# Whole kernel, first version: graph attention with residual and layer norm, on raw engine blocks with hand-written semaphores, a factored-softmax fast path and a general path

A Trainium2 kernel in raw Bass, reviewed for correctness before it was run.

## The reference

~~~python
import numpy as np
import jax
import jax.numpy as jnp
def _softmax(x, axis=-1):
    return jax.nn.softmax(x, axis=axis)
def _gelu(x):
    return jax.nn.gelu(x, approximate=True)
def _silu(x):
    return jax.nn.silu(x)
def _sigmoid(x):
    return jax.nn.sigmoid(x)
def _layernorm(x, axis=-1, eps=1e-5):
    m = jnp.mean(x, axis=axis, keepdims=True)
    v = jnp.var(x, axis=axis, keepdims=True)
    return (x - m) / jnp.sqrt(v + eps)
def _scatter_add(tgt, idx, src, axis=0):
    return tgt.at[idx].add(src)
def _segment_sum(src, seg, n):
    return jax.ops.segment_sum(src, seg, n)
kernel_name = 'mk_adj_resnorm_d1_adj_256_132656'
def setup_inputs(seed: int = 0):
    np.random.seed(seed)
    _w = jnp.asarray
    def _rec_inputs():
        import jax
        import jax.numpy as jnp
        _gk = jax.random.key(seed)
        x = -0.0005207 + 1.001 * jax.random.normal(jax.random.fold_in(_gk, 1), (8192, 256), jnp.float32)
        _w = (1.0 + jnp.arange(8192, dtype=jnp.float32)) ** -0.5
        _w = _w / _w.mean()
        _pij = jnp.clip(0.000488281 * _w[:, None] * _w[None, :], 0.0, 1.0)
        _a = jax.random.uniform(jax.random.fold_in(_gk, 2), (8192, 8192)) < _pij
        adj = _a.astype(jnp.int32)
        return x, adj
    x, adj = _rec_inputs()
    def _L0_gnn_setup():
        import jax, jax.numpy as jnp
        import numpy as np
        N, IN_DIM, OUT_DIM = (8192, 256, 256)
        NEG_INF = -1000000000.0
        key = jax.random.key(seed)
        k1, k2, k3, k4 = jax.random.split(key, 4)
        X = jax.random.normal(k1, (N, IN_DIM), dtype=jnp.float32)
        A = jax.random.randint(k2, (N, N), 0, 2).astype(jnp.int32)
        W_fc = jax.random.normal(k3, (IN_DIM, OUT_DIM), dtype=jnp.float32) * (1.0 / np.sqrt(IN_DIM))
        b_fc = jnp.zeros((OUT_DIM,), dtype=jnp.float32)
        w_att = jax.random.normal(k4, (2 * OUT_DIM,), dtype=jnp.float32) * (1.0 / np.sqrt(2 * OUT_DIM))
        b_att = jnp.zeros((), dtype=jnp.float32)
        return {'X': X, 'A': A, 'W_fc': W_fc, 'b_fc': b_fc, 'w_att': w_att, 'b_att': b_att}
    _L0_gnn_all = _L0_gnn_setup()
    _L0_gnn_in = {k: v for k, v in _L0_gnn_all.items() if k in ('W_fc', 'b_fc', 'w_att', 'b_att', )}
    del _L0_gnn_all
    return {
        "x": x,
        "adj": adj,
        "L0_gnn_W_fc": _L0_gnn_in["W_fc"],
        "L0_gnn_b_fc": _L0_gnn_in["b_fc"],
        "L0_gnn_w_att": _L0_gnn_in["w_att"],
        "L0_gnn_b_att": _L0_gnn_in["b_att"],
    }
def reference(x, adj, L0_gnn_W_fc, L0_gnn_b_fc, L0_gnn_w_att, L0_gnn_b_att):
    import jax
    import jax.numpy as jnp
    def _L0_gnn_ref(X, A, W_fc, b_fc, w_att, b_att):
        import jax, jax.numpy as jnp
        import numpy as np
        N, IN_DIM, OUT_DIM = (8192, 256, 256)
        NEG_INF = -1000000000.0
        H = X @ W_fc + b_fc
        d = H.shape[1]
        s_src = H @ w_att[:d]
        s_dst = H @ w_att[d:]
        scores = s_src[:, None] + s_dst[None, :] + b_att
        scores = jnp.where(A > 0, scores, jnp.float32(NEG_INF))
        alpha = jax.nn.softmax(scores, axis=1)
        return alpha @ H
    x = _layernorm(x + _L0_gnn_ref(x, adj, L0_gnn_W_fc, L0_gnn_b_fc, L0_gnn_w_att, L0_gnn_b_att), axis=-1)
    return x
_drawn_inputs = setup_inputs
def setup_inputs(seed=0):
    import zlib
    import numpy as np
    out = dict(_drawn_inputs(seed))
    spreads = {'L0_gnn_b_fc': (0.0, 0.1)}
    factors = {}
    for name, (base, spread) in spreads.items():
        noise = np.random.default_rng([zlib.crc32(name.encode()), seed]).standard_normal(out[name].shape)
        drawn = base * np.exp(spread * noise) if base else spread * noise
        out[name] = jnp.asarray(drawn.astype(out[name].dtype))
    for name, factor in factors.items():
        out[name] = (out[name] * factor).astype(out[name].dtype)
    return out
~~~

## The kernel

A first version; none has passed the check yet.

The kernel computes H and both attention scores in one fp32 matmul pass. Because the source score cancels in the row softmax, it weights H by exp(s_dst − max) and multiplies by a 0/1 adjacency mask. The weighted H is split into scaled fp16 high and low halves, so the large matmuls run in fp16 at near-fp32 accuracy, while denominators accumulate on the Vector engine. Rows without neighbours receive the mean of H. A range check computed on chip selects this path, or a general masked softmax when the inputs fall outside its bounds.

~~~python
from contextlib import ExitStack
import numpy as np
import concourse.bass as bass
from concourse import mybir
F32 = mybir.dt.float32
F16 = mybir.dt.float16
I32 = mybir.dt.int32
ALU = mybir.AluOpType
ACT = mybir.ActivationFunctionType
AX = mybir.AxisListType
P = 128
N = 8192
D = 256
KH = D // P
NT = N // P
JT = 4
IT = 4
GW = IT * P
NG = NT // IT
NC = NT // JT
CW = JT * GW
XB = 8
XT = NT // XB
XW = KH * XT * P
RAW = 4
MSK = 8
XR = 3
HSHIFT = 4
SLOT = 260
C_DST, C_SRC, C_ONE = D, D + 1, D + 2
EPS = 1e-5
NEG_INF = -1.0e9
HI_SCALE = 2.0 ** 9
LO_STEP = 2.0 ** 11
RANGE_MAX = 8.0
NORM2_MAX = 63.0 ** 2
SCORE_MAX = 1.0e6
L_CHUNK, NUM_CHUNK, DEN_CHUNK, B_CHUNK, C_CHUNK = 9, 10, 5, 14, 15
V_PRE = 6
V_SETUP = 1 + IT + 1
V_CHUNK = 1 + JT + 3 + JT
V_END = 1 + IT
V_GROUP = V_SETUP + 2 * NC * V_CHUNK + V_END
def build(nc, x, xT, adjT, W, b_fc, w_att, b_att, out):
    with ExitStack() as ctx:
        def sb(name, shape, dt=F32):
            return ctx.enter_context(nc.sbuf_tensor(name, shape, dt))
        def sem(name):
            return ctx.enter_context(nc.semaphore(name))
        slots = sb("slots", [P, (NT + HSHIFT) * SLOT])
        Hx = slots[:, :].rearrange("p (t c) -> p t c", c=SLOT)
        G = slots[:, :].bitcast(F16).rearrange("p (t c) -> p t c", c=2 * SLOT)
        x_ring = sb("x_ring", [P, XR * XW])
        lo_src = x_ring[:, 0:2 * JT * D].rearrange("p (s t d) -> p s t d", s=2, t=JT)
        rows = x_ring[:, 2 * JT * D:].rearrange("p (b t d) -> p b t d", b=4, t=IT)
        num, xm, xp, y = (rows[:, b, :, :] for b in range(4))
        raw = sb("raw", [P, RAW * CW], I32)
        mask = sb("mask", [P, MSK * CW], F16)
        work = mask[:, :].bitcast(F32).rearrange("p (s w) -> p s w", w=CW)
        Wx = sb("Wx", [P, KH, D + 2])
        bx = sb("bx", [P, D + 2])
        watt = sb("watt", [P, 2 * D])
        batt = sb("batt", [P, 1])
        ones = sb("ones", [P, P])
        ident = sb("ident", [P, P])
        norm2 = sb("norm2", [P, NT])
        Hsum = sb("Hsum", [P, 2, D])
        meanH = sb("meanH", [P, D])
        part = sb("part", [P, 5])
        full = sb("full", [P, 5])
        limit = sb("limit", [P, 5])
        within = sb("within", [P, 5])
        least = sb("least", [P, 1])
        flag = sb("flag", [P, 1], I32)
        shift = sb("shift", [P, 1])
        step_bias = sb("step_bias", [P, 1])
        e = sb("e", [P, NT])
        e_hi = sb("e_hi", [P, NT])
        e_lo = sb("e_lo", [P, NT])
        den_part = sb("den_part", [P, 2, GW])
        den_sum = sb("den_sum", [P, GW])
        lo = sb("lo", [P, IT, D])
        den = sb("den", [P, IT])
        empty = sb("empty", [P, IT])
        rden = sb("rden", [P, IT])
        xg = sb("xg", [P, 2, IT, D])
        stats = sb("stats", [P, IT, 6])
        mv = sb("mv", [P, IT, 2])
        var = sb("var", [P, IT])
        rstd = sb("rstd", [P, IT])
        mhalf = sb("mhalf", [P, IT])
        outg = sb("outg", [P, 2, IT, D])
        junk = outg[:, :, :, :].rearrange("p a t d -> p (a t) d")
        square = junk[:, 6:8, :]
        banks = ctx.enter_context(nc.psum_tensor("banks", [P, 8, 512], F32))
        wx_in = sem("wx_in")
        x_in = [sem(f"x_in{i}") for i in range(XR)]
        raw_in = [sem(f"raw_in{i}") for i in range(RAW)]
        const_set = sem("const_set")
        wx_set = sem("wx_set")
        h_mm = sem("h_mm")
        h_set = sem("h_set")
        sq_set = sem("sq_set")
        hs_set = sem("hs_set")
        mean_mm = sem("mean_mm")
        mean_set = sem("mean_set")
        part_set = sem("part_set")
        full_set = sem("full_set")
        v_pre = sem("v_pre")
        e_set = sem("e_set")
        es_set = sem("es_set")
        seen = sem("seen")
        hi_set = sem("hi_set")
        losrc_set = sem("losrc_set")
        g_set = sem("g_set")
        mask_set = sem("mask_set")
        mm_done = sem("mm_done")
        den_step = sem("den_step")
        dsum_set = sem("dsum_set")
        den_mm = sem("den_mm")
        lo_set = sem("lo_set")
        num_set = sem("num_set")
        small = sem("small")
        x_load = [sem("x_load0"), sem("x_load1")]
        xm_set = sem("xm_set")
        xp_set = sem("xp_set")
        y_set = sem("y_set")
        st_set = sem("st_set")
        mv_set = sem("mv_set")
        var_set = sem("var_set")
        rstd_set = sem("rstd_set")
        out_set = sem("out_set")
        stored = [sem("stored0"), sem("stored1")]
        v_step = sem("v_step")
        src_mm = sem("src_mm")
        max_set = sem("max_set")
        p_set = sem("p_set")
        p_mm = sem("p_mm")
        x_rows = x.rearrange("(g t p) d -> g p t d", t=IT, p=P)
        out_rows = out.rearrange("(g t p) d -> g p t d", t=IT, p=P)
        def load_chunk(sp, n, slot):
            return sp.dma_start(raw[:, slot * CW:(slot + 1) * CW], adjT[n, :, :])
        def raw_slot(c):
            s = c % RAW
            return raw[:, s * CW:(s + 1) * CW]
        def mask_slot(c):
            s = c % MSK
            return mask[:, s * CW:(s + 1) * CW]
        def wait_reg(eng, semaphore, value):
            eng.wait_ge(semaphore, value)
            eng.sem_inc(seen, 1)
        block = ctx.enter_context(nc.Block())
        @block.sync
        def _(sp):
            for i in range(XR):
                sp.dma_start(x_ring[:, i * XW:(i + 1) * XW], xT[i, :, :]).then_inc(x_in[i], 16)
            for i in range(XR, XB):
                sp.wait_ge(h_mm, XT * (i - XR + 1))
                sp.dma_start(x_ring[:, (i % XR) * XW:(i % XR + 1) * XW], xT[i, :, :]).then_inc(x_in[i % XR], 16)
            for c in range(RAW):
                load_chunk(sp, c, c).then_inc(raw_in[c], 16)
            def group(q, par):
                g = 2 * q + par
                first = isinstance(q, int) and q == 0
                for c in range(NC):
                    if not (first and par == 0 and c < RAW):
                        sp.wait_ge(mask_set, NC * g + c - RAW + 1)
                        load_chunk(sp, NC * g + c, c % RAW).then_inc(raw_in[c % RAW], 16)
                    if c == 6 and not first:
                        store(q - 1, par)
                    if c == 8:
                        if not first:
                            sp.wait_ge(xp_set, IT * (g - 1))
                        sp.dma_start(xg[:, par, :, :], x_rows[g, :, :, :]).then_inc(x_load[par], 16)
            def store(q, par):
                sp.wait_ge(out_set, IT * (2 * q + par + 1))
                sp.dma_start(out_rows[2 * q + par, :, :, :], outg[:, par, :, :]).then_inc(stored[par], 16)
            def fast():
                for par in range(2):
                    group(0, par)
                with sp.Fori(1, NG // 2) as q:
                    for par in range(2):
                        group(q, par)
                for par in range(2):
                    store(NG // 2 - 1, par)
                for par in range(2):
                    sp.wait_ge(stored[par], 16 * (NG // 2))
            def general():
                with sp.Fori(0, NG) as g:
                    sp.wait_ge(v_step, g * V_GROUP)
                    sp.dma_start(xg[:, 0, :, :], x_rows[g, :, :, :]).then_inc(x_load[0], 16)
                    for s in range(2 * NC):
                        sp.wait_ge(v_step, g * V_GROUP + V_SETUP + s * V_CHUNK + 1)
                        if s < NC - RAW:
                            n = NC * g + s + RAW
                        elif s < 2 * NC - RAW:
                            n = NC * g + (s + RAW - NC)
                        else:
                            n = NC * g + NC + (s + RAW - 2 * NC)
                        load_chunk(sp, n, s % RAW).then_inc(raw_in[s % RAW], 16)
                    sp.wait_ge(v_step, (g + 1) * V_GROUP)
                    sp.dma_start(out_rows[g, :, :, :], outg[:, 0, :, :]).then_inc(stored[0], 16)
                    wait_reg(sp, stored[0], 16 * (g + 1))
                for s in range(RAW):
                    sp.wait_ge(raw_in[s], 16 * (2 * NC // RAW * NG + 1))
            sp.wait_ge(v_pre, V_PRE)
            with sp.If(sp.value_load(flag[0:1, 0:1], min_val=0, max_val=1) != 0):
                fast()
            with sp.Else():
                general()
        @block.gpsimd
        def _(pool):
            nc.gpsimd.memset(ones[:, :], 1.0).then_inc(const_set, 1)
            nc.gpsimd.memset(ident[:, :], 0.0).then_inc(const_set, 1)
            nc.gpsimd.memset(step_bias[:, :], -100.0).then_inc(const_set, 1)
            nc.gpsimd.memset(mhalf[:, :], -0.5).then_inc(const_set, 1)
            nc.gpsimd.memset(Hx[:, :, C_ONE], 1.0).then_inc(const_set, 1)
            nc.gpsimd.memset(limit[:, 0:1], RANGE_MAX).then_inc(const_set, 1)
            nc.gpsimd.memset(limit[:, 2:3], NORM2_MAX).then_inc(const_set, 1)
            nc.gpsimd.memset(limit[:, 1:2], SCORE_MAX).then_inc(const_set, 1)
            nc.gpsimd.memset(limit[:, 3:5], SCORE_MAX).then_inc(const_set, 1)
            pool.wait_ge(const_set, 2)
            nc.gpsimd.affine_select(out=ident[:, :], in_=ident[:, :], compare_op=ALU.not_equal, fill=1.0,
                                    base=0, pattern=[[-1, P]], channel_multiplier=1).then_inc(const_set, 1)
            for t in range(1, NT):
                pool.wait_ge(h_set, t + 1)
                a = Hx[:, HSHIFT, 0:D] if t == 1 else Hsum[:, t % 2, :]
                if t > 1:
                    pool.wait_ge(hs_set, t - 1)
                nc.gpsimd.tensor_tensor(Hsum[:, (t + 1) % 2, :], a, Hx[:, t + HSHIFT, 0:D], ALU.add).then_inc(hs_set, 1)
            pool.wait_ge(part_set, 5)
            nc.gpsimd.partition_all_reduce(full[:, :], part[:, :], P, bass_reduce_max()).then_inc(full_set, 1)
            def rstd_of(mv_count):
                wait_reg(pool, mv_set, IT * mv_count)
                nc.gpsimd.tensor_scalar(var[:, :], mv[:, :, 1], EPS, None, ALU.add).then_inc(var_set, 1)
                pool.wait_ge(var_set, mv_count)
                nc.gpsimd.tensor_tensor(rstd[:, :], var[:, :], mhalf[:, :], ALU.pow).then_inc(rstd_set, 1)
            def finish(q, par):
                h = 2 * q + par
                start = isinstance(q, int) and q == 0 and par == 0
                pool.wait_ge(small, 3 * h + 2)
                pool.wait_ge(x_load[par], 16 * (q + 1))
                for t in range(IT):
                    if not start:
                        wait_reg(pool, xp_set, IT * h)
                    nc.gpsimd.tensor_scalar(xm[:, t, :], meanH[:, :], empty[:, t:t + 1], 1.0, ALU.mult, ALU.mult)\
                      .then_inc(xm_set, 1)
                for t in range(IT):
                    pool.wait_ge(xm_set, IT * h + t + 1)
                    if not start:
                        pool.wait_ge(y_set, IT * h)
                    nc.gpsimd.tensor_tensor(xp[:, t, :], xm[:, t, :], xg[:, par, t, :], ALU.add).then_inc(xp_set, 1)
                rstd_of(h + 1)
            def fast():
                pool.wait_ge(es_set, 1)
                for t in range(NT):
                    b = t // JT
                    if t % JT == 0 and b > 0:
                        pool.wait_ge(losrc_set, JT * b)
                        pool.wait_ge(hi_set, JT * b)
                    nc.gpsimd.tensor_scalar(G[:, t, 0:D], Hx[:, t + HSHIFT, 0:D], e_hi[:, t:t + 1], 1.0,
                                            ALU.mult, ALU.mult).then_inc(hi_set, 1)
                pool.wait_ge(mean_set, 1)
                finish(0, 0)
                with pool.Fori(1, NG // 2) as q:
                    finish(q - 1, 1)
                    finish(q, 0)
                finish(NG // 2 - 1, 1)
            def general():
                with pool.Fori(0, NG) as g:
                    wait_reg(pool, v_step, g * V_GROUP + V_SETUP + NC * V_CHUNK)
                    nc.gpsimd.partition_all_reduce(den_part[:, 1, :], den_part[:, 0, :], P, bass_reduce_max())\
                      .then_inc(max_set, 1)
                    rstd_of(g + 1)
            pool.wait_ge(v_pre, V_PRE)
            with pool.If(pool.value_load(flag[0:1, 0:1], min_val=0, max_val=1) != 0):
                fast()
            with pool.Else():
                general()
        @block.scalar
        def _(act):
            act.dma_start(Wx[:, :, 0:D], W.rearrange("(k p) o -> p k o", p=P)).then_inc(wx_in, 16)
            act.dma_start(watt[:, :], w_att.to_broadcast([P, 2 * D])).then_inc(wx_in, 16)
            act.dma_start(bx[:, 0:D], b_fc.to_broadcast([P, D])).then_inc(wx_in, 16)
            act.dma_start(batt[:, :], b_att.to_broadcast([P, 1])).then_inc(wx_in, 16)
            for t in range(NT):
                act.wait_ge(h_set, t + 1)
                if t >= 2:
                    act.wait_ge(sq_set, t - 1)
                nc.scalar.activation(square[:, t % 2, :], Hx[:, t + HSHIFT, 0:D], ACT.Square,
                                     accum_out=norm2[:, t:t + 1]).then_inc(sq_set, 1)
            act.wait_ge(v_pre, 1)
            nc.scalar.activation(e[:, :], Hx[:, HSHIFT:, C_DST], ACT.Exp, bias=shift[:, 0:1]).then_inc(e_set, 1)
            act.wait_ge(mean_mm, 1)
            nc.scalar.activation(meanH[:, :], banks[:, 4, 0:D], ACT.Copy, scale=1.0 / N).then_inc(mean_set, 1)
            def group(q, par):
                g = 2 * q + par
                zero = isinstance(q, int) and q == 0
                first = zero and par == 0
                for c in range(NC):
                    act.wait_ge(raw_in[c % RAW], 16 * (NC // RAW * g + c // RAW + 1))
                    if not (first and c < MSK):
                        act.wait_ge(mm_done, NC * g + c - MSK + 1)
                        act.wait_ge(den_step, JT * (NC * g + c - MSK + 1))
                    nc.scalar.activation(mask_slot(c), raw_slot(c), ACT.Sigmoid, bias=step_bias[:, 0:1],
                                         scale=200.0).then_inc(mask_set, 1)
                    if first:
                        if c >= 2:
                            act.wait_ge(g_set, c - 1)
                        for t in range(JT * c, JT * (c + 1)):
                            nc.scalar.activation(lo_src[:, c % 2, t % JT, :], Hx[:, t + HSHIFT, 0:D], ACT.Copy,
                                                 scale=e_lo[:, t:t + 1]).then_inc(losrc_set, 1)
                    if c == L_CHUNK and not first:
                        lo_out(q if par else q - 1, 1 - par)
            def lo_out(q, par):
                h = 2 * q + par
                act.wait_ge(mm_done, NC * (h + 1))
                if not (isinstance(q, int) and q == 0 and par == 0):
                    act.wait_ge(num_set, h)
                for t in range(IT):
                    nc.scalar.activation(lo[:, t, :], banks[:, IT * par + t, D:2 * D], ACT.Copy,
                                         scale=1.0 / LO_STEP).then_inc(lo_set, 1)
            def fast():
                act.wait_ge(const_set, 10)
                act.wait_ge(es_set, 2)
                for par in range(2):
                    group(0, par)
                with act.Fori(1, NG // 2) as q:
                    for par in range(2):
                        group(q, par)
                lo_out(NG // 2 - 1, 1)
            def general():
                with act.Fori(0, NG) as g:
                    for c in range(NC):
                        act.wait_ge(v_step, g * V_GROUP + V_SETUP + (NC + c + 1) * V_CHUNK)
                        act.wait_ge(p_mm, NC * g + c)
                        nc.scalar.activation(work[:, 3, :], work[:, 2, :], ACT.Exp).then_inc(p_set, 1)
            act.wait_ge(v_pre, V_PRE)
            with act.If(act.value_load(flag[0:1, 0:1], min_val=0, max_val=1) != 0):
                fast()
            with act.Else():
                general()
        @block.vector
        def _(dve):
            dve.wait_ge(wx_in, 64)
            for k in range(KH):
                for col in range(2):
                    half = watt[:, (1 - col) * D:(2 - col) * D]
                    nc.vector.tensor_tensor_reduce(out=junk[:, 2 * k + col, :], in0=Wx[:, k, 0:D], in1=half, scale=1.0,
                                                   scalar=0.0, op0=ALU.mult, op1=ALU.add,
                                                   accum_out=Wx[:, k, D + col:D + col + 1]).then_inc(wx_set, 1)
            for col in range(2):
                half = watt[:, (1 - col) * D:(2 - col) * D]
                nc.vector.tensor_tensor_reduce(out=junk[:, 4 + col, :], in0=bx[:, 0:D], in1=half, scale=1.0,
                                               scalar=0.0, op0=ALU.mult, op1=ALU.add,
                                               accum_out=bx[:, D + col:D + col + 1]).then_inc(wx_set, 1)
            dve.wait_ge(wx_set, 6)
            for t in range(NT):
                dve.wait_ge(h_mm, t + 1)
                nc.vector.tensor_tensor(Hx[:, t + HSHIFT, 0:D + 2], banks[:, t % 8, 0:D + 2], bx[:, :], ALU.add)\
                  .then_inc(h_set, 1)
            dve.wait_ge(h_set, NT)
            s_dst = Hx[:, HSHIFT:, C_DST]
            nc.vector.tensor_reduce(part[:, 0:1], s_dst, AX.X, ALU.max).then_inc(part_set, 1)
            nc.vector.tensor_reduce(part[:, 1:2], s_dst, AX.X, ALU.min, negate=True).then_inc(part_set, 1)
            nc.vector.tensor_reduce(part[:, 3:4], Hx[:, HSHIFT:, C_SRC], AX.X, ALU.max,
                                    apply_absolute_value=True).then_inc(part_set, 1)
            nc.vector.tensor_reduce(part[:, 4:5], batt[:, :], AX.X, ALU.max,
                                    apply_absolute_value=True).then_inc(part_set, 1)
            dve.wait_ge(sq_set, NT)
            nc.vector.tensor_reduce(part[:, 2:3], norm2[:, :], AX.X, ALU.max).then_inc(part_set, 1)
            dve.wait_ge(full_set, 1)
            nc.vector.tensor_scalar(shift[:, :], full[:, 0:1], -1.0, None, ALU.mult).then_inc(v_pre, 1)
            nc.vector.tensor_tensor(within[:, 0:1], full[:, 0:1], full[:, 1:2], ALU.add).then_inc(v_pre, 1)
            nc.vector.tensor_reduce(within[:, 1:2], full[:, 0:1], AX.X, ALU.max, apply_absolute_value=True).then_inc(v_pre, 1)
            dve.wait_ge(const_set, 10)
            dve.wait_ge(v_pre, 3)
            nc.vector.tensor_tensor(within[:, 2:5], full[:, 2:5], limit[:, 2:5], ALU.is_le).then_inc(v_pre, 1)
            nc.vector.tensor_tensor(within[:, 0:2], within[:, 0:2], limit[:, 0:2], ALU.is_le).then_inc(v_pre, 1)
            dve.wait_ge(v_pre, 5)
            nc.vector.tensor_reduce(flag[:, :], within[:, :], AX.X, ALU.min).then_inc(v_pre, 1)
            dve.wait_ge(e_set, 1)
            nc.vector.tensor_scalar(e_hi[:, :], e[:, :], HI_SCALE, None, ALU.mult).then_inc(es_set, 1)
            nc.vector.tensor_scalar(e_lo[:, :], e[:, :], HI_SCALE * LO_STEP, None, ALU.mult).then_inc(es_set, 1)
            def moments(count):
                for t in range(IT):
                    dve.wait_ge(y_set, count + t + 1)
                    nc.vector.bn_stats(stats[:, t, :], y[:, t, :]).then_inc(st_set, 1)
                for t in range(IT):
                    wait_reg(dve, st_set, count + t + 1)
                    nc.vector.bn_aggr(mv[:, t, :], stats[:, t, :]).then_inc(mv_set, 1)
            def group(q, par):
                g = 2 * q + par
                zero = isinstance(q, int) and q == 0
                first = zero and par == 0
                prev = (q if par else q - 1, 1 - par)
                for c in range(NC):
                    if first:
                        dve.wait_ge(hi_set, JT * (c + 1))
                        dve.wait_ge(losrc_set, JT * (c + 1))
                        tiles = slice(JT * c, JT * (c + 1))
                        nc.vector.scalar_tensor_tensor(out=G[:, tiles, D:2 * D], in0=G[:, tiles, 0:D], scalar=-LO_STEP,
                                                       in1=lo_src[:, c % 2, :, :], op0=ALU.mult, op1=ALU.add)\
                          .then_inc(g_set, 1)
                    dve.wait_ge(mask_set, NC * g + c + 1)
                    for t in range(JT):
                        k = JT * c + t
                        m = mask_slot(c)[:, t * GW:(t + 1) * GW]
                        acc = den_part[:, k % 2, :]
                        if k < 2:
                            if not first:
                                dve.wait_ge(dsum_set, g)
                            nc.vector.tensor_scalar(acc, m, e[:, k:k + 1], None, ALU.mult).then_inc(den_step, 1)
                        else:
                            dve.wait_ge(den_step, NT * g + k - 1)
                            nc.vector.scalar_tensor_tensor(out=acc, in0=m, scalar=e[:, k:k + 1], in1=acc,
                                                           op0=ALU.mult, op1=ALU.add).then_inc(den_step, 1)
                    if not first:
                        if c == NUM_CHUNK:
                            numerators(*prev)
                        if c == B_CHUNK:
                            denominators(*prev)
                            residual(*prev)
                        if c == C_CHUNK:
                            normalise(*prev)
                dve.wait_ge(den_step, NT * (g + 1))
                if not first:
                    dve.wait_ge(den_mm, g)
                nc.vector.tensor_tensor(den_sum[:, :], den_part[:, 0, :], den_part[:, 1, :], ALU.add)\
                  .then_inc(dsum_set, 1)
            def numerators(q, par):
                h = 2 * q + par
                start = isinstance(q, int) and q == 0 and par == 0
                own = banks[:, IT * par:IT * (par + 1), :]
                dve.wait_ge(lo_set, IT * (h + 1))
                if not start:
                    dve.wait_ge(y_set, IT * h)
                nc.vector.tensor_tensor(num[:, :, :], own[:, :, 0:D], lo[:, :, :], ALU.add).then_inc(num_set, 1)
            def denominators(q, par):
                h = 2 * q + par
                start = isinstance(q, int) and q == 0 and par == 0
                own = banks[:, IT * par:IT * (par + 1), :]
                dve.wait_ge(den_mm, h + 1)
                nc.vector.tensor_scalar(den[:, :], own[:, :, D], 1e-30, HI_SCALE, ALU.max, ALU.mult).then_inc(small, 1)
                if not start:
                    dve.wait_ge(xm_set, IT * h)
                nc.vector.tensor_scalar(empty[:, :], own[:, :, D], 0.0, None, ALU.is_equal).then_inc(small, 1)
                dve.wait_ge(small, 3 * h + 1)
                nc.vector.reciprocal(rden[:, :], den[:, :]).then_inc(small, 1)
            def residual(q, par):
                h = 2 * q + par
                start = isinstance(q, int) and q == 0 and par == 0
                dve.wait_ge(num_set, h + 1)
                dve.wait_ge(small, 3 * h + 3)
                if not start:
                    dve.wait_ge(out_set, IT * h)
                    dve.wait_ge(rstd_set, h)
                for t in range(IT):
                    dve.wait_ge(xp_set, IT * h + t + 1)
                    nc.vector.scalar_tensor_tensor(out=y[:, t, :], in0=num[:, t, :], scalar=rden[:, t:t + 1],
                                                   in1=xp[:, t, :], op0=ALU.mult, op1=ALU.add).then_inc(y_set, 1)
                moments(IT * h)
            def normalise(q, par):
                h = 2 * q + par
                dve.wait_ge(rstd_set, h + 1)
                if not (isinstance(q, int) and q == 0):
                    dve.wait_ge(stored[par], 16 * q)
                for t in range(IT):
                    nc.vector.tensor_scalar(outg[:, par, t, :], y[:, t, :], mv[:, t, 0:1], rstd[:, t:t + 1],
                                            ALU.subtract, ALU.mult).then_inc(out_set, 1)
            def fast():
                for par in range(2):
                    group(0, par)
                with dve.Fori(1, NG // 2) as q:
                    for par in range(2):
                        group(q, par)
                last = (NG // 2 - 1, 1)
                numerators(*last)
                denominators(*last)
                residual(*last)
                normalise(*last)
            def general():
                raw_f, score, diff = work[:, 0, :], work[:, 1, :], work[:, 2, :]
                row_max, row_max_all = den_part[:, 0, :], den_part[:, 1, :]
                src_cols = rden
                src_all = xm[:, 0:2, :].rearrange("p t d -> p (t d)")
                diag = lo[:, 0:2, :].rearrange("p t d -> p (t d)")
                def tile(ap, t):
                    return ap[:, t * GW:(t + 1) * GW]
                with dve.Fori(0, NG) as g:
                    done = [0]
                    def step(instruction):
                        done[0] += 1
                        instruction.then_inc(v_step, 1)
                        dve.wait_ge(v_step, g * V_GROUP + done[0])
                    step(nc.vector.tensor_copy(src_cols[:, :], Hx[:, bass.ds(IT * g + HSHIFT, IT), C_SRC]))
                    for t in range(IT):
                        step(nc.vector.tensor_scalar(diag[:, t * P:(t + 1) * P], ident[:, :], src_cols[:, t:t + 1], None,
                                                     ALU.mult))
                    dve.wait_ge(src_mm, g + 1)
                    step(nc.vector.tensor_copy(src_all, banks[:, 4, :]))
                    for s in range(2 * NC):
                        c = s % NC
                        dve.wait_ge(raw_in[s % RAW], 16 * (2 * NC // RAW * g + s // RAW + 1))
                        step(nc.vector.tensor_scalar(raw_f, raw_slot(s), 0.0, None, ALU.is_gt))
                        for t in range(JT):
                            k = JT * c + t
                            step(nc.vector.tensor_scalar(tile(score, t), src_all, Hx[:, k + HSHIFT, C_DST:C_DST + 1],
                                                         batt[:, 0:1], ALU.add, ALU.add))
                        step(nc.vector.tensor_tensor(score, score, raw_f, ALU.mult))
                        step(nc.vector.tensor_scalar(raw_f, raw_f, 1.0, -NEG_INF, ALU.subtract, ALU.mult))
                        if s > NC:
                            dve.wait_ge(p_set, NC * g + s - NC)
                        elif s == 0:
                            dve.wait_ge(p_set, NC * g)
                        step(nc.vector.tensor_tensor(diff, score, raw_f, ALU.add))
                        if s == NC:
                            dve.wait_ge(max_set, g + 1)
                        for t in range(JT):
                            if s == 0 and t == 0:
                                step(nc.vector.tensor_copy(row_max, tile(diff, t)))
                            elif s < NC:
                                step(nc.vector.tensor_tensor(row_max, row_max, tile(diff, t), ALU.max))
                            else:
                                step(nc.vector.tensor_tensor(tile(diff, t), tile(diff, t), row_max_all, ALU.subtract))
                    dve.wait_ge(p_mm, NC * (g + 1))
                    dve.wait_ge(x_load[0], 16 * (g + 1))
                    step(nc.vector.reciprocal(rden[:, :], banks[:, 0:IT, C_ONE]))
                    for t in range(IT):
                        nc.vector.scalar_tensor_tensor(out=y[:, t, :], in0=banks[:, t, 0:D], scalar=rden[:, t:t + 1],
                                                       in1=xg[:, 0, t, :], op0=ALU.mult, op1=ALU.add).then_inc(y_set, 1)
                    moments(IT * g)
                    dve.wait_ge(rstd_set, g + 1)
                    dve.wait_ge(stored[0], 16 * g)
                    for t in range(IT):
                        step(nc.vector.tensor_scalar(outg[:, 0, t, :], y[:, t, :], mv[:, t, 0:1], rstd[:, t:t + 1],
                                                     ALU.subtract, ALU.mult))
                    assert done[0] == V_GROUP
            dve.wait_ge(v_pre, V_PRE)
            with dve.If(dve.value_load(flag[0:1, 0:1], min_val=0, max_val=1) != 0):
                fast()
            with dve.Else():
                general()
        @block.tensor
        def _(pe):
            pe.wait_ge(wx_set, 6)
            for t in range(NT):
                blk, tt = t // XT, t % XT
                if tt == 0:
                    pe.wait_ge(x_in[blk % XR], 16 * (blk // XR + 1))
                if t >= 8:
                    pe.wait_ge(h_set, t - 7)
                xt = x_ring[:, (blk % XR) * XW:(blk % XR + 1) * XW].rearrange("p (k n) -> p k n", k=KH)
                for k in range(KH):
                    last = nc.tensor.matmul(banks[:, t % 8, 0:D + 2], xt[:, k, tt * P:(tt + 1) * P], Wx[:, k, :],
                                            start=(k == 0), stop=(k == KH - 1))
                last.then_inc(h_mm, 1)
            pe.wait_ge(const_set, 10)
            pe.wait_ge(hs_set, NT - 1)
            pe.wait_ge(h_set, NT)
            nc.tensor.matmul(banks[:, 4, 0:D], ones[:, :], Hsum[:, NT % 2, :], start=True, stop=True)\
              .then_inc(mean_mm, 1)
            def group(q, par):
                g = 2 * q + par
                zero = isinstance(q, int) and q == 0
                first = zero and par == 0
                for c in range(NC):
                    pe.wait_ge(mask_set, NC * g + c + 1)
                    if first:
                        pe.wait_ge(g_set, c + 1)
                    if c == 0 and zero and par == 1:
                        pe.wait_ge(mean_set, 1)
                    if c == 0 and not zero:
                        pe.wait_ge(num_set, g - 1)
                        pe.wait_ge(small, 3 * (g - 1))
                    for t in range(JT):
                        for i in range(IT):
                            at = t * GW + i * P
                            last = nc.tensor.matmul(banks[:, IT * par + i, :], mask_slot(c)[:, at:at + P],
                                                    G[:, JT * c + t, 0:2 * D], start=(c == 0 and t == 0),
                                                    stop=(c == NC - 1 and t == JT - 1))
                    last.then_inc(mm_done, 1)
                    if c == DEN_CHUNK and not first:
                        denominators(q if par else q - 1, 1 - par)
            def denominators(q, par):
                h = 2 * q + par
                pe.wait_ge(dsum_set, h + 1)
                pe.wait_ge(num_set, h + 1)
                for i in range(IT):
                    last = nc.tensor.matmul(banks[:, IT * par + i, D:D + 1], den_sum[:, i * P:(i + 1) * P], ones[:, 0:1],
                                            start=True, stop=True)
                last.then_inc(den_mm, 1)
            def fast():
                for par in range(2):
                    group(0, par)
                with pe.Fori(1, NG // 2) as q:
                    for par in range(2):
                        group(q, par)
                denominators(NG // 2 - 1, 1)
            def general():
                pe.wait_ge(mean_set, 1)
                with pe.Fori(0, NG) as g:
                    pe.wait_ge(v_step, g * V_GROUP + 1 + IT)
                    nc.tensor.matmul(banks[:, 4, :], ones[:, :],
                                     lo[:, 0:2, :].rearrange("p t d -> p (t d)"), start=True, stop=True)\
                      .then_inc(src_mm, 1)
                    for c in range(NC):
                        pe.wait_ge(p_set, NC * g + c + 1)
                        for t in range(JT):
                            for i in range(IT):
                                at = t * GW + i * P
                                last = nc.tensor.matmul(banks[:, i, 0:D + 3], work[:, 3, at:at + P],
                                                        Hx[:, JT * c + t + HSHIFT, 0:D + 3],
                                                        start=(c == 0 and t == 0), stop=(c == NC - 1 and t == JT - 1))
                        last.then_inc(p_mm, 1)
            pe.wait_ge(v_pre, V_PRE)
            with pe.If(pe.value_load(flag[0:1, 0:1], min_val=0, max_val=1) != 0):
                fast()
            with pe.Else():
                general()
def bass_reduce_max():
    return bass.bass_isa.ReduceOp.max
def kernel(**inputs):
    import concourse.bacc as bacc
    from concourse.bass_utils import run_bass_kernel_spmd
    x = np.ascontiguousarray(inputs["x"])
    adj = np.asarray(inputs["adj"])
    xT = np.ascontiguousarray(x.reshape(XB, XT * P, KH, P).transpose(0, 3, 2, 1)).reshape(XB, P, XW)
    adjT = np.empty((NG * NC + RAW, P, CW), adj.dtype)
    adjT[:NG * NC] = adj.reshape(NG, GW, NC, JT, P).transpose(0, 2, 4, 3, 1).reshape(NG * NC, P, CW)
    adjT[NG * NC:] = adjT[:RAW]
    arrays = {
        "x": x, "xT": xT, "adjT": adjT,
        "W": np.ascontiguousarray(inputs["L0_gnn_W_fc"]),
        "b_fc": np.asarray(inputs["L0_gnn_b_fc"]).reshape(1, D),
        "w_att": np.asarray(inputs["L0_gnn_w_att"]).reshape(1, 2 * D),
        "b_att": np.asarray(inputs["L0_gnn_b_att"]).reshape(1, 1),
    }
    nc = bacc.Bacc("TRN2", target_bir_lowering=False, num_devices=1)
    args = [nc.dram_tensor(f"in_{k}", a.shape, mybir.dt.from_np(a.dtype), kind="ExternalInput").ap()
            for k, a in arrays.items()]
    out = nc.dram_tensor("out", (N, D), F32, kind="ExternalOutput").ap()
    build(nc, *args, out)
    r = run_bass_kernel_spmd(nc, [{f"in_{k}": a for k, a in arrays.items()}], core_ids=[0])
    return r.results[0]["out"]
~~~

## The check

The check is the build for the chip, then a run in the instruction-level simulator with its race detector on. The run must end, and the outputs must be finite and agree with the reference within bounds. The ways it can end:

A. it passes
B. a data race: two accesses to the same memory (SBUF, PSUM or DRAM) that nothing orders, a PSUM bank conflict among them
C. a semaphore race: a wait that different increments can meet, or an increment or clear that is not ordered with a wait and can change what the wait sees
D. deadlock or hang: instructions wait on each other for ever, whether the build finds the cycle, the simulator stops, or the run times out
E. NaN or inf turns up in an output or on the way
F. wrong values: finite, but they differ from the reference by more than the check allows
G. a read of memory that was never written or still holds another tile's data, or an access out of bounds
H. the build refuses the kernel: no space, an operand or instruction that the hardware rules do not allow, or a check of the builder such as low-precision accumulation
I. the chip stops the program with an error

## The review, before the run

**Path taken.** `flag` needs s_dst range ≤ 8, row norm² ≤ 3969 and bounded scores. With s_dst deviation near 0.7, the range over 8192 rows is about 5.6, and norm² peaks near 420. The fast path therefore runs. The general path must only build; its step count is 6 + 32·12 + 5 = 395, so `assert done[0] == V_GROUP` holds.

**`slots` shared by Hx and G.** G slot t overwrites H tile t−4. Before batch b, Pool waits `losrc_set` and `hi_set` ≥ 4b, which covers tiles up to 4b−1. DVE writes the low half only after both reach 4(c+1). C_DST starts at byte 1024 of a slot and G ends there. Squares and H sums finish before `v_pre` reaches 6. Safe.

**Rings.**
- `raw`: reload waits `mask_set` ≥ 16g+c−3. Each slot has its own semaphore, with one DMA in flight.
- `mask`: chunk c waits `mm_done` ≥ 16g+c−7 and `den_step` ≥ 4 times that count, so both readers are covered.
- `x_ring`: reload waits on `h_mm`. Its later aliases `lo_src` and `rows` start after all H tiles are done.
- `lo_src`: reuse waits `g_set` ≥ c−1.
- `xg` and `outg`: guarded by `xp_set` ≥ 4(g−1) and `stored[par]` ≥ 16q.

**Schedule inversion, the obvious deadlock suspect.** PE stops after chunk 5 of group g for `num_set` ≥ g, which DVE produces only at chunk 10. By then `mm_done` is 16g+6, so ACT may write masks through chunk 13. `lo_out` comes at chunk 9 and needs only `mm_done` ≥ 16g and `num_set` ≥ g−1. DVE reaches chunk 10 and releases PE. DVE chunk 14 then needs `den_mm`, which PE has been freed to issue. SP's store at chunk 6 and load at chunk 8 depend only on group g−1 work. No cycle.

**PSUM.** Groups alternate between banks 0–3 and 4–7. ACT reads the low half, `lo_set` releases DVE, and `num_set` releases PE to write column D. Reuse waits `num_set` ≥ g−1 and `small` ≥ 3(g−1). The mean in bank 4 is guarded by `mean_set`. Each bank has one open accumulation group. The denominator's `start=True` comes after the accumulation group in that bank has finished, so clearing that bank's written-bits is harmless.

**Epilogue.** `residual` waits `out_set` ≥ 4h and `rstd_set` ≥ h. This closes reuse of `y`, `mv`, `stats`, `var` and `rstd`. `xm`, `xp`, `empty`, `num` and `lo` each have a reverse wait. `den_part` waits `dsum_set`, and `den_sum` waits `den_mm`.

**Counts.** Pool gives ten `const_set` increments. Stores number 7+1 per parity, matching `16 * (NG // 2)`. `seen` is never waited on.

**Uninitialised reads.** All columns of `part` and `limit` are written. The unwritten column 259 of Hx is never read.

**Space.** About 198 KB per partition, below roughly 208 KiB usable.

**Numerics.** |H| ≤ 63 gives a high half ≤ 32256, and the scaled remainder also fits fp16. Sigmoid at ±100 rounds to exactly 0 or 1 in fp16. Empty rows have denominator exactly 0, numerator 0 and a finite reciprocal, and receive `meanH`. bn_aggr's variance matches `jnp.var`. Host layouts of `xT` and `adjT` match the indexing.

**Least trust.** What the builder accepts: register-valued waits (some wrapped in `wait_reg`, others not), the min reduction of `within` into int32 `flag`, Pool `ALU.pow`, and many symbolic wait values per loop. Next is the strided C_ONE memset. It is unordered with DVE's H writes but touches different bytes, so it matters only if overlap is judged by bounding range.

Chances: A 66%, B 6%, C 4%, D 5%, E 1%, F 5%, G 2%, H 9%, I 2%.

Forecast: A

## The result

The version passed the check.

## Why

No earlier try and no run with a part left out is shown. The pass settles that the kernel built, ended, raised no race and agreed with the reference. The reasons below are read from the code, and every slip named is not run.

**G written over H.** `Hx` tile t lies in slot t+4, so `G[:, t, ...]` lands on H tile t−4. Before batch b, Pool waits `pool.wait_ge(losrc_set, JT * b)` and `pool.wait_ge(hi_set, JT * b)`. Batch b covers H tiles 4b−4 to 4b−1, and both of their readers are then done. The shift equals `JT`. With `HSHIFT = 3` the last tile of the batch would overwrite H tile 4b, which these waits do not cover.

**PE held at chunk 5.** In code order, PE's `denominators` sits at chunk 5 of group g and waits `pe.wait_ge(num_set, h + 1)`, which is g. DVE raises that at chunk 10, after taking the mask of chunk 10.
- PE has already posted `mm_done` 16g+6, and ACT's chunk 10 needs only 16g+3.
- `den_step` must reach 4(16g+3), which DVE has passed by then.
- `lo_out` at chunk 9 asks for `mm_done` 16g and `num_set` g−1, both from earlier groups.

So chunk 10's mask arrives and PE is released. With `MSK = 4`, ACT's chunk 10 would need 16g+7, which PE cannot post while held, so the fast path would hang (and `work`, a view of `mask`, would keep only two of the four slots that the general path indexes). `DEN_CHUNK = 1` gives 16g+2 and hangs likewise.

**PSUM.** Groups alternate between banks 0–3 and 4–7. ACT reads the low half, then `lo_set` lets DVE read the high half, then `num_set` lets PE write column D. Column D is the first column of the low half, so without that wait PE could overwrite a value still to be read. The `start=True` there clears the whole bank's written-bits, as the Trainium skill's "PSUM — Partial Sum Buffer" states. The group in that bank has already finished, so nothing more accumulates on it. Reuse two groups later waits `num_set` ≥ g−1 and `small` ≥ 3(g−1).

**Rings.** Each raw slot has its own semaphore, and a reload waits until `mask_set` shows the previous chunk converted. A mask slot waits for both readers, PE through `mm_done` and DVE through `den_step`.

**A low wait on a busy semaphore.** `pool.wait_ge(const_set, 2)` follows nine increments. It still means that `ident` is zeroed: `ident` is the second memset, and each Pool core takes its instructions in order.

**Empty rows.** These are common. The expected degree of row i is about 4·w_i, and w falls to about 0.5 in the last rows, so the degree is near 2 and roughly 13% of those rows have no neighbour. Their denominator is exactly 0. The `1e-30` floor keeps the reciprocal finite, and `empty` adds `meanH`, which is what a uniform softmax over equal −1e9 scores gives. Without the floor, 0 times infinity would be NaN.

**Split precision.** The high half is at most 63·512 = 32256. Its rounding error is at most 8, which times 2048 is 16384, so both halves fit fp16.

**Not settled.** The branch taken is not printed. The estimated s_dst range, about 5.6 against the limit of 8, points to the fast path, so the general path was built and probably not run. What `seen` is for is not shown; no wait reads it.

## On a chip

The pass does not print what the Sigmoid table returns at −100 and +100, where the masks need exactly 0 and 1 in fp16, nor how far the Exp table's error moves the weights. The Trainium skill's "ScalarE: Activation LUTs" describes both functions as piecewise cubics with error budgets (40 ULP for sigmoid, 400 for exp). No chip run is shown.

## The review in hindsight

The forecast was right. The deciding step was the schedule inversion: the review named PE's stop at chunk 5 and DVE's release at chunk 10. It then counted `mm_done` as 16g+6, so that ACT may go on through chunk 13. That turned the most likely hang into a margin of three chunks. The G-over-H overlap was closed the same way, tile against wait value.

There are real gaps. The review called empty rows safe without asking how many there are; by the degree estimate they are several hundred of the 8192 rows, and `empty`, the floor and `meanH` carry them. It counted ten `const_set` increments but did not discuss why the early `pool.wait_ge(const_set, 2)` means the right two.

Its least trust went to what the builder accepts: the min reduction into the int32 `flag`, Pool `ALU.pow` and the register-valued waits. It left these open, and the build settled them. The unordered `C_ONE` memset drew no report either. It writes column 258, while DVE writes columns 0 to 257.

## What to carry to other kernels

When one engine waits in the middle of a group for work that another engine does later in the same group, write down the counts already posted at that point and check that every ring between them is deep enough to reach the release. When a converted copy is laid over its source, compare the overlap shift with the batch covered by one wait. For masked or sparse inputs, estimate how often the degenerate row occurs, because its guard may decide the result. Check that a column write into a PSUM bank is ordered with every reader of that bank, since PE writing a bank and quadrant while another engine reads it is a collision even at other columns. Since `start=True` clears the whole bank's written-bits on every quadrant it writes, though not its data, check also that no accumulation group in that bank and those quadrants is still open.
